# A change to a kernel

A Trainium2 kernel in Tile for eight cores. Each change is traced through the code before it is run; then its result is given, and at the end why.

## The reference

~~~python
import numpy as np
import jax
import jax.numpy as jnp
def _softmax(x, axis=-1):
    return jax.nn.softmax(x, axis=axis)
def _gelu(x):
    return jax.nn.gelu(x, approximate=True)
def _silu(x):
    return jax.nn.silu(x)
def _sigmoid(x):
    return jax.nn.sigmoid(x)
def _layernorm(x, axis=-1, eps=1e-05):
    m = jnp.mean(x, axis=axis, keepdims=True)
    v = jnp.var(x, axis=axis, keepdims=True)
    return (x - m) / jnp.sqrt(v + eps)
def _scatter_add(tgt, idx, src, axis=0):
    return tgt.at[idx].add(src)
def _segment_sum(src, seg, n):
    return jax.ops.segment_sum(src, seg, n)
kernel_name = 'mk_adj_resnorm_d2_adj_r2_9e34f1'
def setup_float32(seed: int=0):
    np.random.seed(seed)
    _w = jnp.asarray
    def _rec_inputs():
        import jax
        import jax.numpy as jnp
        _gk = jax.random.key(0)
        x = -0.0005207 + 1.001 * jax.random.normal(jax.random.fold_in(_gk, 1), (4096, 256), jnp.float32)
        _w = (1.0 + jnp.arange(4096, dtype=jnp.float32)) ** (-0.5)
        _w = _w / _w.mean()
        _pij = jnp.clip(0.00195312 * _w[:, None] * _w[None, :], 0.0, 1.0)
        _a = jax.random.uniform(jax.random.fold_in(_gk, 2), (4096, 4096)) < _pij
        _af = _a.astype(jnp.float32)
        adj = _af
        return (x, adj)
    x, adj = _rec_inputs()
    def _L0_gnn_setup():
        import jax, jax.numpy as jnp
        import numpy as np
        N = 2048
        INPUT_DIM = 256
        KEY_DIM = 64
        OUT_DIM = 256
        N_HEADS = 8
        IDENTITY_BIAS = 0.01
        MASK_VAL = 1e+16
        def _xavier(key, shape, gain=np.sqrt(2.0)):
            std = gain * np.sqrt(2.0 / (shape[-2] + shape[-1]))
            return jax.random.normal(key, shape, dtype=jnp.float32) * np.float32(std)
        key = jax.random.key(0)
        kx, ka, kk, kq, kv, ko = jax.random.split(key, 6)
        node_matrix = jax.random.normal(kx, (N, INPUT_DIM), dtype=jnp.float32)
        adjacency_matrix = jax.random.bernoulli(ka, 0.01, (N, N)).astype(jnp.float32)
        Wks = _xavier(kk, (N_HEADS, INPUT_DIM, KEY_DIM))
        Wqs = _xavier(kq, (N_HEADS, INPUT_DIM, KEY_DIM))
        Wvs = _xavier(kv, (N_HEADS, INPUT_DIM, KEY_DIM))
        Wo = _xavier(ko, (N_HEADS, KEY_DIM, OUT_DIM))
        return {'node_matrix': node_matrix, 'adjacency_matrix': adjacency_matrix, 'Wks': Wks, 'Wqs': Wqs, 'Wvs': Wvs, 'Wo': Wo}
    _L0_gnn_all = _L0_gnn_setup()
    _L0_gnn_in = {k: v for k, v in _L0_gnn_all.items() if k in ('Wks', 'Wqs', 'Wvs', 'Wo')}
    del _L0_gnn_all
    def _L1_gnn_setup():
        import jax, jax.numpy as jnp
        import numpy as np
        N = 8192
        F_IN = 256
        F_OUT = 256
        key = jax.random.key(0)
        k = jax.random.split(key, 6)
        h = jax.random.normal(k[0], (N, F_IN), dtype=jnp.float32)
        adj = jax.random.uniform(k[1], (N, N), dtype=jnp.float32)
        W_neigh = jax.random.normal(k[2], (F_OUT, F_IN), dtype=jnp.float32) * (1.0 / np.sqrt(F_IN))
        b_neigh = jax.random.normal(k[3], (F_OUT,), dtype=jnp.float32) * 0.01
        W_self = jax.random.normal(k[4], (F_OUT, F_IN), dtype=jnp.float32) * (1.0 / np.sqrt(F_IN))
        b_self = jax.random.normal(k[5], (F_OUT,), dtype=jnp.float32) * 0.01
        return {'h': h, 'adj': adj, 'W_neigh': W_neigh, 'b_neigh': b_neigh, 'W_self': W_self, 'b_self': b_self}
    _L1_gnn_all = _L1_gnn_setup()
    _L1_gnn_in = {k: v for k, v in _L1_gnn_all.items() if k in ('W_neigh', 'b_neigh', 'W_self', 'b_self')}
    del _L1_gnn_all
    return {'x': x, 'adj': adj, 'L0_gnn_Wks': _L0_gnn_in['Wks'], 'L0_gnn_Wqs': _L0_gnn_in['Wqs'], 'L0_gnn_Wvs': _L0_gnn_in['Wvs'], 'L0_gnn_Wo': _L0_gnn_in['Wo'], 'L1_gnn_W_neigh': _L1_gnn_in['W_neigh'], 'L1_gnn_b_neigh': _L1_gnn_in['b_neigh'], 'L1_gnn_W_self': _L1_gnn_in['W_self'], 'L1_gnn_b_self': _L1_gnn_in['b_self']}
def reference_float32(x, adj, L0_gnn_Wks, L0_gnn_Wqs, L0_gnn_Wvs, L0_gnn_Wo, L1_gnn_W_neigh, L1_gnn_b_neigh, L1_gnn_W_self, L1_gnn_b_self):
    import jax
    import jax.numpy as jnp
    def _L0_gnn_ref(node_matrix, adjacency_matrix, Wks, Wqs, Wvs, Wo):
        import jax, jax.numpy as jnp
        import numpy as np
        N = 2048
        INPUT_DIM = 256
        KEY_DIM = 64
        OUT_DIM = 256
        N_HEADS = 8
        IDENTITY_BIAS = 0.01
        MASK_VAL = 1e+16
        def _xavier(key, shape, gain=np.sqrt(2.0)):
            std = gain * np.sqrt(2.0 / (shape[-2] + shape[-1]))
            return jax.random.normal(key, shape, dtype=jnp.float32) * np.float32(std)
        n = node_matrix.shape[0]
        kd = Wks.shape[-1]
        eye = jnp.eye(n, dtype=node_matrix.dtype)
        adj = jnp.maximum(adjacency_matrix, eye)
        q = jnp.einsum('nd,hdk->hnk', node_matrix, Wqs)
        k = jnp.einsum('nd,hdk->hnk', node_matrix, Wks)
        v = jnp.einsum('nd,hdk->hnk', node_matrix, Wvs)
        scores = jnp.einsum('hqk,hmk->hqm', q, k) * kd ** (-0.5)
        scores = scores + IDENTITY_BIAS * eye - MASK_VAL * (1.0 - adj)
        att = jax.nn.softmax(scores, axis=-1)
        return jnp.einsum('hqm,hmk,hko->qo', att, v, Wo)
    def _L1_gnn_ref(h, adj, W_neigh, b_neigh, W_self, b_self):
        import jax, jax.numpy as jnp
        import numpy as np
        N = 8192
        F_IN = 256
        F_OUT = 256
        deg = jnp.sum(adj, axis=1, keepdims=True) + 1e-05
        adj_norm = adj / deg
        h_neigh = adj_norm @ h
        out = h_neigh @ W_neigh.T + b_neigh + h @ W_self.T + b_self
        return jax.nn.relu(out)
    x = _layernorm(x + _L0_gnn_ref(x, adj, L0_gnn_Wks, L0_gnn_Wqs, L0_gnn_Wvs, L0_gnn_Wo), axis=-1)
    x = _layernorm(x + _L1_gnn_ref(x, adj, L1_gnn_W_neigh, L1_gnn_b_neigh, L1_gnn_W_self, L1_gnn_b_self), axis=-1)
    return x
_drawn_inputs = setup_float32
def setup_float32(seed=0):
    import zlib
    import numpy as np
    out = dict(_drawn_inputs(seed))
    spreads = {}
    factors = {'L1_gnn_b_neigh': 8.0, 'L1_gnn_b_self': 8.0}
    for name, (base, spread) in spreads.items():
        noise = np.random.default_rng([zlib.crc32(name.encode()), seed]).standard_normal(out[name].shape)
        drawn = base * np.exp(spread * noise) if base else spread * noise
        out[name] = jnp.asarray(drawn.astype(out[name].dtype))
    for name, factor in factors.items():
        out[name] = (out[name] * factor).astype(out[name].dtype)
    return out
def setup_inputs():
    return {k: jnp.asarray(v).astype(jnp.bfloat16) for k, v in setup_float32(0).items()}
def reference(**inputs):
    out = reference_float32(**{k: v.astype(jnp.float32) for k, v in inputs.items()})
    return jax.tree.map(lambda v: v.astype(jnp.bfloat16), out)
~~~

## The kernel

This version passes the check below.

~~~python
import ml_dtypes
import numpy as np
import concourse.bass as bass
from concourse import mybir
A = mybir.AluOpType
F = mybir.ActivationFunctionType
X = mybir.AxisListType.X
BF = mybir.dt.bfloat16
F32 = mybir.dt.float32
F16 = mybir.dt.float16
U32 = mybir.dt.uint32
TA, TB = 4, 8
P = 128
NI = 4
NH = 8
NT = 32
BIG = 1.0e16
def input_shard_spec():
    return {}
def ap_of(t, offset, pattern):
    return bass.AP(t.tensor if hasattr(t, "tensor") else t, offset, pattern)
def kernel(tc, ins, outs):
    nc = tc.nc
    x, adj = ins["x"], ins["adj"]
    Wk, Wq, Wv, Wo = (ins["L0_gnn_" + n] for n in ("Wks", "Wqs", "Wvs", "Wo"))
    Wn, bn = ins["L1_gnn_W_neigh"], ins["L1_gnn_b_neigh"]
    Ws, bs = ins["L1_gnn_W_self"], ins["L1_gnn_b_self"]
    out = outs[0]
    pid = nc.sync.partition_id()
    bfn = ml_dtypes.bfloat16
    cb = np.zeros((P, 5 * P + 2), np.float32)
    cb[:, 0:P] = np.eye(P)
    kk, mm = np.meshgrid(np.arange(P), np.arange(P), indexing="ij")
    cb[:, P:2 * P] = np.where(kk < mm, 0.0, -1.0)
    cb[:, 2 * P:3 * P] = (np.arange(P) - P)[None, :]
    cb[:, 3 * P:4 * P] = np.eye(P)
    cb[:64, 4 * P] = 1.0
    cb[64:, 4 * P + 1] = 1.0
    cb[:, 4 * P + 2:] = 1.0
    cb_d = nc.inline_tensor(cb.astype(bfn), name="cb_c")
    cf = np.zeros((P, P), np.float32)
    cf[:, 0:32] = (np.arange(32) % TA != 0)[None, :]
    cf[:, 32:64] = (np.arange(32) % TB != 0)[None, :]
    cf[:, 64:P] = np.concatenate([np.eye(64), np.eye(64)], 0)
    cf_d = nc.inline_tensor(cf, name="cf_c")
    nid_d = nc.inline_tensor(np.tile(np.arange(8, dtype=np.float32)[:, None, None], (1, P, 1)), name="nid_c")
    xr = x[:, :].rearrange("(p i c) d -> c p i d", i=NI, c=8)
    adr = adj[:, :].rearrange("(p i c) m -> c p i m", i=NI, c=8)
    from contextlib import ExitStack
    with ExitStack() as es:
        cp = es.enter_context(tc.sbuf_pool(name="consts", bufs=1))
        wp = es.enter_context(tc.sbuf_pool(name="work", bufs=2))
        inner = es.enter_context(ExitStack())
        pp = es.enter_context(tc.psum_pool(name="ps", bufs=2))
        adjp = inner.enter_context(tc.sbuf_pool(name="adjp", bufs=1))
        ohp = inner.enter_context(tc.sbuf_pool(name="ohp", bufs=4))
        ep = inner.enter_context(tc.sbuf_pool(name="ep", bufs=4))
        b01 = cp.tile([P, 1], F32, name="b01")
        nc.vector.memset(b01[:], 0.01)
        mh5 = cp.tile([P, 1], F32, name="mh5")
        nc.vector.memset(mh5[:], -0.5)
        warm = cp.tile([P, 512], BF, name="warm")
        nc.vector.memset(warm[:], 0.0)
        tab = cp.tile([P, 1], F32, name="tab")
        nc.scalar.activation(tab[:], b01[:], F.Exp)
        aT = cp.tile([P, NI, 32, 129], F16, name="aT")
        ids = cp.tile([P, 32], F32, name="ids")
        nc.gpsimd.iota(ids[:], pattern=[[1, 32]], base=-2048, channel_multiplier=32, allow_small_or_imprecise_dtypes=True)
        for i in range(NI):
            nc.gpsimd.tensor_copy(aT[:, i, :, 64], ids[:])
        xg = cp.tile([P, NI, 12, 256], BF, name="xg")
        def heat(n):
            for k in range(n):
                pw = pp.tile([P, 512], F32, name="pw", tag="z%d" % (k % 3), bufs=1)
                nc.tensor.matmul(pw[:], lhsT=warm[:, 0:P], rhs=warm[:], start=True, stop=True)
        heat(12)
        ao = [adjp.tile([P, 4096], BF, name="ao", bufs=4) for i in range(NI)]
        xo = cp.tile([P, NI, 256], BF, name="xo")
        wq = cp.tile([P, 2, NH, 64], BF, name="wq")
        wk = cp.tile([P, 2, NH, 64], BF, name="wk")
        wv = cp.tile([P, 2, NH, 64], BF, name="wv")
        cbt = cp.tile([P, 5 * P + 2], BF, name="cbt")
        nc.scalar.dma_start(out=cbt[:], in_=cb_d[:, :])
        def load_w(t, w):
            for a in range(2):
                nc.sync.dma_start(out=t[:, a], in_=w[:, a * P:(a + 1) * P, :].rearrange("h p k -> p h k"))
        def load_a(i):
            nc.sync.dma_start(out=ao[i][:], in_=adr[bass.ds(pid, 1), :, i, :].rearrange("c p m -> (c p) m"))
        load_a(0)
        nc.sync.dma_start(out=xo[:], in_=xr[bass.ds(pid, 1)].rearrange("c p i d -> (c p) i d"))
        load_w(wq, Wq)
        load_w(wk, Wk)
        cft = cp.tile([P, P], F32, name="cft")
        nc.sync.dma_start(out=cft[:], in_=cf_d[:, :])
        dg16 = cp.tile([P, NI], BF, name="dg16")
        for i in range(NI):
            nc.sync.dma_start(out=dg16[:, i:i + 1], in_=bass.AP(adj, pid * 4097 + i * 8 * 4097, [[32 * 4097, P], [1, 1]]))
        load_a(1)
        load_w(wv, Wv)
        load_a(2)
        wo = cp.tile([P, 4, 256], BF, name="wo")
        nc.sync.dma_start(out=wo[:], in_=Wo[:, :, :].rearrange("(b t) k o -> (t k) b o", t=2))
        wn = cp.tile([P, 2, 256], BF, name="wn")
        ws = cp.tile([P, 2, 256], BF, name="ws")
        nc.sync.dma_start(out=wn[:], in_=Wn[:, :].rearrange("(a p) d -> p a d", p=P))
        nc.sync.dma_start(out=ws[:], in_=Ws[:, :].rearrange("(a p) d -> p a d", p=P))
        brow = cp.tile([P, 2, 256], BF, name="brow")
        nc.sync.dma_start(out=brow[0:1, 0, :], in_=bn[None, :])
        nc.sync.dma_start(out=brow[0:1, 1, :], in_=bs[None, :])
        load_a(3)
        ident, rankm, iom = cbt[:, 0:P], cbt[:, P:2 * P], cbt[:, 2 * P:3 * P]
        idsel, ones = cbt[:, 3 * P:4 * P + 2], cbt[:, 4 * P + 2:]
        def copy(k, dst, src):
            (nc.scalar.copy if k else nc.vector.tensor_copy)(dst, src)
        ring = [0]
        def bank(shape, dt, wide=True):
            tags = ("m", "z0", "sc", "m", "z1", "pk", "m", "z2") if wide else ("m",)
            ring[0] += 1
            tag = tags[ring[0] % len(tags)]
            return pp.tile(shape, dt, name="bk", tag=tag, bufs=3 if tag == "m" else 1)
        def transposes(dst, srcs, k=0, wide=True):
            for j, (d, ss) in enumerate(zip(dst, srcs)):
                pt = bank([P, len(ss), P], BF, wide)
                for e, s1 in enumerate(ss):
                    nc.tensor.transpose(pt[:, e, :], s1, ident)
                copy((j + k) % 2, d, pt[:])
        wkT = cp.tile([P, 4, 256], BF, name="wkT")
        xoT = cp.tile([P, 2, NI, P], BF, name="xoT")
        qT = cp.tile([P, 4, 512], BF, name="qT")
        qps = {}
        def head_blocks(w):
            return [[w[:, a, 2 * b:2 * b + 2, :].rearrange("p h k -> p (h k)") for a in range(2)] for b in range(4)]
        def prep_q():
            transposes([wkT[:, b].rearrange("p (a d) -> p a d", a=2) for b in range(4)], head_blocks(wk))
            transposes([xoT[:, a] for a in range(2)], [[xo[:, i, a * P:(a + 1) * P] for i in range(NI)] for a in range(2)])
            for b in range(4):
                pm = bank([P, 512], F32)
                for a in range(2):
                    nc.tensor.matmul(pm[:], lhsT=wq[:, a, 2 * b:2 * b + 2, :].rearrange("p h k -> p (h k)"),
                                     rhs=xoT[:, a].rearrange("p i q -> p (i q)"), start=(a == 0), stop=(a == 1))
                (nc.scalar.mul if b % 2 else nc.vector.tensor_scalar_mul)(qT[:, b, :], pm[:], 0.125)
        def prep_qp(i, wide=False):
            qps[i] = ep.tile([P, 2, 2, NH, 64], BF, name="qp", bufs=2)
            for a in range(2):
                pm = [bank([P, 4, P], F32, wide) for f in range(2)]
                for b in range(4):
                    for f in range(2):
                        r = slice(64 * f, 64 * f + 64)
                        nc.tensor.matmul(pm[f][:, b, :], lhsT=wkT[r, b, a * P:(a + 1) * P], rhs=qT[r, b, i * P:(i + 1) * P], start=True, stop=True)
                for f in range(2):
                    copy(f if wide else 0, qps[i][:, a, :, f::2, :].rearrange("p g h q -> p h g q"), pm[f][:].rearrange("p h (g q) -> p h g q", g=2))
                yield
        maskT = cp.tile([P, NI, 12, 64], BF, name="maskT")
        idx = cp.tile([P, NI, 12], U32, name="idx")
        over = cp.tile([P, NI], F32, name="over")
        selfm = cp.tile([P, NI, 64], BF, name="selfm")
        slots = cp.tile([P, NI, 64], BF, name="slots")
        io8 = cp.tile([P, P, 8], BF, name="io8")
        nc.vector.tensor_copy(io8[:], iom.unsqueeze(2).to_broadcast([P, P, 8]))
        def lists_t(i, wide=False):
            v = ao[i][:].rearrange("p (m t) -> p t m", t=32)
            pres = wp.tile([P, 2, 32], BF, name="pres")
            for j, t0 in enumerate(range(0, 32, 3)):
                n = min(3, 32 - t0)
                pt = bank([P, 3, 130], F32, wide)
                for e in range(n):
                    nc.tensor.matmul(pt[:, e], lhsT=v[:, t0 + e, :], rhs=idsel, start=True, stop=True)
                nc.vector.tensor_scalar_min(pres[:, :, t0:t0 + n].rearrange("p g t -> p t g"), pt[:, 0:n, P:P + 2], 1.0)
                o = bass.AP(aT[:].tensor, aT[:, i, t0, 0].offset, [list(aT[:].ap[0]), [129, n], [65, 2], [1, 64]])
                copy(j % (2 if wide else 4) != 1, o, pt[:, 0:n, 0:P].rearrange("p t (g q) -> p t g q", g=2))
                yield
            incl = wp.tile([P, 64], BF, name="incl")
            pf = pres[:].rearrange("p g t -> p (g t)")
            nc.vector.tensor_tensor_scan(incl[:], cft[:, 0:64], pf, 0.0, op0=A.mult, op1=A.add)
            ps = pp.tile([P, 512], F32, name="ps", tag="m", bufs=3)
            nc.tensor.matmul(ps[:, 0:64], lhsT=rankm, rhs=pf, start=True, stop=False)
            nc.tensor.matmul(ps[:, 0:64], lhsT=ones, rhs=incl[:], start=False, stop=True)
            nc.vector.scalar_tensor_tensor(slots[:, i, :], pf, -128.0, ps[:, 0:64], op0=A.mult, op1=A.add)
            ov = wp.tile([P, 64], F32, name="ov")
            nc.vector.tensor_tensor_reduce(ov[:], ps[:, 0:64], pf, 1.0, 0.0, op0=A.mult, op1=A.max, accum_out=over[:, i:i + 1])
            sw = wp.tile([P, 1], F32, name="sw")
            nc.vector.tensor_scalar(sw[:], dg16[:, i:i + 1], -float(np.exp(-0.01)), 1.0, op0=A.mult, op1=A.add)
            nc.vector.tensor_scalar(selfm[:, i, :], cft[:, 64:128], sw[:], None, op0=A.mult)
            yield
        def lists_u(i):
          for us in ([0, 1], [2, 3], [4, 5], [6, 7], [8, 9], [10, 11]) if i == 0 else ([0, 1, 2, 3], [4, 5, 6, 7], [8, 9, 10, 11]):
            pk = pp.tile([P, 4, 65], F32, name="pk", tag="pk", bufs=1)
            inA = us[0] < 8
            for e, u in enumerate(us):
                ts = [u * TA + k for k in range(TA)] if inA else [(u - 8) * TB + k for k in range(TB)]
                if not inA or e % 2 == 0:
                    oh = ohp.tile([P, P, 8], BF, name="oh")
                    col = ts[0] if inA else 32 + ts[0]
                    nc.vector.tensor_tensor(oh[:], io8[:], slots[:, i, col:col + 8].unsqueeze(1).to_broadcast([P, P, 8]), op=A.is_equal)
                for k, t in enumerate(ts):
                    nc.tensor.matmul(pk[:, e, :], lhsT=oh[:, :, t % 8], rhs=aT[:, i, t, 0:65] if inA else aT[:, i, t, 64:129],
                                     start=(k == 0), stop=(k == len(ts) - 1))
                    yield
            (m0, i0), n = (0, 64) if inA else (1, 0), len(us)
            nc.vector.tensor_scalar_add(idx[:, i, us[0]:us[0] + n], pk[:, 0:n, i0], 2048.0)
            nc.scalar.copy(maskT[:, i, us[0]:us[0] + n, :], pk[:, 0:n, m0:m0 + 64])
            for u in us:
                nc.gpsimd.indirect_dma_start(out=xg[:, i, u, :256], out_offset=None, in_=x[:, :],
                                             in_offset=bass.IndirectOffsetOnAxis(ap=idx[:, i, u:u + 1], axis=0))
        zTs = {}
        lsum = cp.tile([P, NI, 2, 4], F32, name="lsum")
        def bc(m):
            return m.unsqueeze(1).to_broadcast([P, NH, 64])
        pselfs, zs, xts, lastexp = {}, {}, {}, [None]
        def qrhs(a, i, g):
            return qps[i][:, a, g].rearrange("p h q -> p (h q)")
        def attn_self(i):
            sc = pp.tile([P, 512], F32, name="sc", tag="sc", bufs=1)
            for a in range(2):
                for g in range(2):
                    r = slice(64 * g, 64 * g + 64)
                    nc.tensor.matmul(sc[r, :], lhsT=xoT[:, a, i, r], rhs=qrhs(a, i, g), start=(a == 0), stop=(a == 1))
            e0 = ep.tile([P, NH, 64], BF, name="e0")
            nc.scalar.activation(e0[:].rearrange("p h q -> p (h q)"), sc[:], F.Exp, bias=b01[:])
            pselfs[i] = ep.tile([P, NH, 64], BF, name="pself", bufs=2)
            nc.vector.tensor_tensor(pselfs[i][:], e0[:], bc(selfm[:, i, :]), op=A.mult)
        def fetch(i, u):
            pt = pp.tile([P, 2, P], BF, name="ptx", tag="m", bufs=3)
            for a in range(2):
                nc.tensor.transpose(pt[:, a, :], xg[:, i, u, a * P:(a + 1) * P], ident)
            xts[i, u] = ep.tile([P, 2, P], BF, name="xt")
            nc.scalar.copy(xts[i, u][:], pt[:])
        def zacc(z, lhs, rhs, start, stop, r=slice(0, P)):
            for b in range(4):
                w = lhs[:, 2 * b:2 * b + 2, :].rearrange("p h q -> p (h q)")
                nc.tensor.matmul(z[b // 2][:, b % 2, :], lhsT=w, rhs=rhs, start=start and b % 2 == 0, stop=stop and b % 2 == 1)
                nc.tensor.matmul(z[2][:, b:b + 1], lhsT=w, rhs=ones[r, 0:1], start=start and b == 0, stop=stop and b == 3)
        def attn_u(i, u):
            g = 0 if u < 8 else 1
            xt = xts.pop((i, u))
            sc = pp.tile([P, 512], F32, name="sc", tag="sc", bufs=1)
            for a in range(2):
                nc.tensor.matmul(sc[:], lhsT=xt[:, a, :], rhs=qrhs(a, i, g), start=(a == 0), stop=(a == 1))
            e0 = ep.tile([P, NH, 64], BF, name="e0")
            lastexp[0] = nc.scalar.activation(e0[:].rearrange("p h q -> p (h q)"), sc[:], F.Exp)
            e1 = ep.tile([P, NH, 64], BF, name="e1")
            nc.vector.tensor_tensor(e1[:], e0[:], bc(maskT[:, i, u, :]), op=A.mult)
            return e1
        def attn_z(i, u, e1):
            g = 0 if u < 8 else 1
            if u in (0, 8):
                zs[i, g] = [pp.tile([P, 2, 256] if b < 2 else [P, 4], F32, name="z%d" % b, tag="z%d" % b, bufs=1) for b in range(3)]
                r = slice(64 * g, 64 * g + 64)
                zacc(zs[i, g], pselfs[i][r], xo[r, i, :], True, False, r)
            zacc(zs[i, g], e1, xg[:, i, u, :256], False, u in (7, 11))
            if u in (7, 11):
                finish_z(i, g)
        def finish_z(i, g):
            z = zs.pop((i, g))
            rl = wp.tile([P, 4], F32, name="rl")
            zn = ep.tile([P, 4, 256], BF, name="zn", bufs=2)
            nc.vector.tensor_copy(lsum[:, i, g, :], z[2][:])
            nc.vector.reciprocal(rl[:], lsum[:, i, g, :])
            for b in range(4):
                (nc.vector.tensor_scalar_mul if b % 2 else nc.scalar.mul)(zn[:, b, :], z[b // 2][:, b % 2, :], rl[:, b:b + 1])
            r = slice(64 * g, 64 * g + 64)
            if g == 0:
                zTs[i] = ep.tile([P, 2, NH, P], BF, name="zT", bufs=2)
            for a in range(2):
                pt = pp.tile([P, 4, P], BF, name="pt", tag="m", bufs=3)
                for b in range(4):
                    nc.tensor.transpose(pt[:, b, :], zn[:, b, a * P:(a + 1) * P], ident)
                copy(a, zTs[i][:, a, :, r], pt[:].rearrange("p b (h q) -> p (b h) q", h=2))
        wnT = cp.tile([P, 2, 256], BF, name="wnT")
        wsT = cp.tile([P, 2, 256], BF, name="wsT")
        def prep_n():
            for t, w in ((wnT, wn), (wsT, ws)):
                transposes([t[:, a].rearrange("p (o d) -> p o d", o=2) for a in range(2)],
                           [[w[:, o, a * P:(a + 1) * P] for o in range(2)] for a in range(2)], wide=False)
        rdeg = cp.tile([P, NI], F32, name="rdeg")
        junk = ep.tile([P, 1024], BF, name="junk", bufs=1)
        dsum = cp.tile([P, NI, 4], F32, name="dsum")
        def degree(i, k, behind):
            with tc.issue_after(behind.ins):
                nc.scalar.activation(junk[:], ao[i][:, 1024 * k:1024 * k + 1024], F.Copy, accum_out=dsum[:, i, k:k + 1])
            if k == 3:
                nc.vector.tensor_reduce(rdeg[:, i:i + 1], dsum[:, i, :], axis=X, op=A.add)
                nc.vector.tensor_scalar_add(rdeg[:, i:i + 1], rdeg[:, i:i + 1], 1e-5)
                nc.vector.reciprocal(rdeg[:, i:i + 1], rdeg[:, i:i + 1])
        def layernorm(dst, src, dst2=None):
            st = wp.tile([P, 6], F32, name="st")
            nc.vector.bn_stats(st[:], src)
            mv = wp.tile([P, 2], F32, name="mv")
            nc.vector.bn_aggr(mv[:], st[:])
            ve = wp.tile([P, 1], F32, name="ve")
            nc.vector.tensor_scalar_add(ve[:], mv[:, 1:2], 1e-5)
            rs = wp.tile([P, 1], F32, name="rs")
            nc.gpsimd.tensor_tensor(rs[:], ve[:], mh5[:], op=A.pow)
            nc.vector.tensor_scalar(dst, src, mv[:, 0:1], rs[:], op0=A.subtract, op1=A.mult)
            if dst2 is not None:
                nc.vector.tensor_scalar(dst2, src, mv[:, 0:1], rs[:], op0=A.subtract, op1=A.mult)
        mine = cp.tile([P, NI, 256], BF, name="mine")
        x1f = cp.tile([P, NI, 256], F32, name="x1f")
        every = cp.tile([P, NI, 8, 256], BF, name="every")
        wslf = cp.tile([P, NI, 256], F32, name="wslf")
        x1T = cp.tile([P, 2, NI, P], BF, name="x1T")
        def epilogue(i, pool):
            zT = zTs.pop(i)
            po = pp.tile([P, 4, P], F32, name="po", tag="m", bufs=3)
            for b in range(4):
                for a in range(2):
                    for h in range(2):
                        nc.tensor.matmul(po[64 * h:64 * h + 64, b, :], lhsT=wv[:, a, 2 * b + h, :], rhs=zT[:, a, 2 * b + h, :], start=(a == 0), stop=(a == 1))
            oT = pool.tile([P, 4, P], BF, name="oT", bufs=2)
            nc.scalar.copy(oT[:], po[:])
            pm = pp.tile([P, 512], F32, name="pm", tag="m", bufs=3)
            for b in range(4):
                nc.tensor.matmul(pm[:, :256], lhsT=oT[:, b, :], rhs=wo[:, b, :], start=(b == 0), stop=(b == 3))
            r1 = wp.tile([P, 256], F32, name="r1")
            nc.vector.tensor_tensor(r1[:], pm[:, :256], xo[:, i, :], op=A.add)
            layernorm(mine[:, i, :], r1[:], x1f[:, i, :])
        def self_part(i):
            transposes([x1T[:, :, i, :]], [[mine[:, i, a * P:(a + 1) * P] for a in range(2)]], wide=False)
            pn = pp.tile([P, 512], F32, name="pn", tag="m", bufs=3)
            for a in range(2):
                nc.tensor.matmul(pn[:, :256], lhsT=x1T[:, a, i, :], rhs=wsT[:, a, :], start=(a == 0), stop=False)
            for k in range(2):
                nc.tensor.matmul(pn[:, :256], lhsT=ones[0:1, :], rhs=brow[0:1, k, :], start=False, stop=(k == 1))
            nc.scalar.copy(wslf[:, i, :], pn[:, :256])
        def dense(fb):
            xa = every[:].rearrange("p i c d -> p (i c) d")
            nc.sync.dma_start(out=xa, in_=x[:, :].rearrange("(t p) d -> p t d", p=P))
            xT = fb.tile([P, 2, 4096], BF, name="xT")
            for t in range(0, NT, 2):
                transposes([xT[:, a, t * P:(t + 2) * P].rearrange("p (t q) -> p t q", t=2) for a in range(2)],
                           [[xa[:, t + e, a * P:(a + 1) * P] for e in range(2)] for a in range(2)], wide=False)
            row = fb.tile([P, 1], F32, name="row")
            iot = fb.tile([P, 512], F32, name="iot")
            nc.gpsimd.iota(iot[:], pattern=[[1, 512]], base=0, channel_multiplier=-32, allow_small_or_imprecise_dtypes=True)
            nc.sync.dma_start(out=row[:], in_=nid_d[bass.ds(pid, 1)].rearrange("c p o -> (c p) o"))
            for i in range(NI):
                bias = fb.tile([P, 4096], BF, name="bias")
                nc.sync.dma_start(out=bias[:], in_=adr[bass.ds(pid, 1), :, i, :].rearrange("c p m -> (c p) m"))
                for n in range(8):
                    b = bias[:, n * 512:(n + 1) * 512]
                    eye = fb.tile([P, 512], F32, name="eye")
                    nc.vector.tensor_scalar(eye[:], iot[:], float(n * 512 - 8 * i), row[:], op0=A.add, op1=A.is_equal)
                    nc.vector.tensor_tensor(b, b, eye[:], op=A.max)
                    nc.vector.tensor_scalar(b, b, 1.0, BIG, op0=A.subtract, op1=A.mult)
                    nc.vector.scalar_tensor_tensor(b, eye[:], 0.01, b, op0=A.mult, op1=A.add)
                zTs[i] = fb.tile([P, 2, NH, P], BF, name="zTd")
                for h in range(NH):
                    r = slice(64 * (h % 2), 64 * (h % 2) + 64)
                    qh = fb.tile([P, 2, P], BF, name="qh")
                    for a in range(2):
                        pm = bank([P, 512], F32, wide=False)
                        nc.tensor.matmul(pm[:, 0:P], lhsT=wkT[r, h // 2, a * P:(a + 1) * P], rhs=qT[r, h // 2, i * P:(i + 1) * P], start=True, stop=True)
                        nc.vector.tensor_copy(qh[:, a, :], pm[:, 0:P])
                    sc = fb.tile([P, 4096], F32, name="scd")
                    for n in range(8):
                        pm = bank([P, 512], F32, wide=False)
                        for a in range(2):
                            nc.tensor.matmul(pm[:], lhsT=qh[:, a, :], rhs=xT[:, a, n * 512:(n + 1) * 512], start=(a == 0), stop=(a == 1))
                        nc.vector.tensor_tensor(sc[:, n * 512:(n + 1) * 512], pm[:], bias[:, n * 512:(n + 1) * 512], op=A.add)
                    nm = fb.tile([P, 1], F32, name="nm")
                    nc.vector.tensor_reduce(nm[:], sc[:], axis=X, op=A.max, negate=True)
                    pr = fb.tile([P, 4096], BF, name="pr")
                    l = fb.tile([P, 1], F32, name="l")
                    nc.scalar.activation(pr[:], sc[:], F.Exp, bias=nm[:], accum_out=l[:])
                    rl = fb.tile([P, 1], F32, name="rld")
                    nc.vector.reciprocal(rl[:], l[:])
                    nc.vector.tensor_scalar_mul(pr[:], pr[:], rl[:])
                    pz = [pp.tile([P, 512], F32, name="pzd", tag="z%d" % a, bufs=1) for a in range(2)]
                    for t in range(0, NT, 4):
                        prT = fb.tile([P, 4, P], BF, name="prT")
                        transposes([prT[:]], [[pr[:, (t + e) * P:(t + e + 1) * P] for e in range(4)]], wide=False)
                        for e in range(4):
                            for a in range(2):
                                nc.tensor.matmul(pz[a][:, :P], lhsT=xa[:, t + e, a * P:(a + 1) * P], rhs=prT[:, e, :], start=(t + e == 0), stop=(t + e == NT - 1))
                    for a in range(2):
                        copy(a, zTs[i][:, a, h, :], pz[a][:, :P])
                epilogue(i, fb)
                self_part(i)
            with tc.collective(replica_groups=[list(range(8))], shared_outs=[every[:]], sems=NI) as cc:
                for i in range(NI):
                    cc.remote_dma_broadcast_einops(every[:, i], mine[:, i, :], remote_sem=cc.sems[i], repeat="R p f -> S p R f")
                    cc.wait_inc(cc.sems[i], 16, acquire=[every[:, i]])
        def pull(gen, n):
            for _ in range(n):
                if next(gen, "end") == "end":
                    return
        pull(lists_t(0, wide=True), 99)
        g0 = lists_u(0)
        pull(g0, 8)
        prep_q()
        pull(prep_qp(0, wide=True), 99)
        pull(g0, 99)
        steps = [(i, u) for i in range(NI) for u in range(12)]
        for (i, u) in steps[:3]:
            fetch(i, u)
        ok = cp.tile([P, 2], BF, name="ok")
        oks = cp.tile([P, 8, 2], BF, name="oks")
        flag = cp.tile([P, 1], U32, name="flag")
        LO, HI = 1.0e-25, 1.0e20
        def verdict(cc):
            lf = lsum[:].rearrange("p i g b -> p (i g b)")
            v = wp.tile([P, 36], F32, name="v", bufs=1)
            nc.vector.tensor_scalar(v[:, 0:32], lf, LO, None, op0=A.is_ge)
            nc.vector.scalar_tensor_tensor(v[:, 0:32], lf, HI, v[:, 0:32], op0=A.is_le, op1=A.mult)
            nc.vector.tensor_scalar(v[:, 32:36], over[:], 127.5, None, op0=A.is_le)
            nc.vector.tensor_reduce(ok[:, 0:1], v[:], axis=X, op=A.min)
            nc.vector.tensor_copy(ok[:, 1:2], ok[:, 0:1])
            cc.remote_dma_broadcast_einops(oks[:], ok[:], remote_sem=cc.sems[NI], repeat="R p f -> S p R f")
            cc.wait_inc(cc.sems[NI], 16, acquire=[oks[:]])
        with tc.collective(replica_groups=[list(range(8))], shared_outs=[every[:], oks[:]], sems=NI + 1) as cc:
            def send(i):
                cc.remote_dma_broadcast_einops(every[:, i], mine[:, i, :], remote_sem=cc.sems[i], repeat="R p f -> S p R f")
                cc.wait_inc(cc.sems[i], 16, acquire=[every[:, i]])
            e1s = {}
            for k, (i, u) in enumerate(steps):
                if u == 0:
                    more = i + 1 < NI
                    gt, gu, gq = (lists_t(i + 1), lists_u(i + 1), prep_qp(i + 1)) if more else [iter(())] * 3
                    attn_self(i)
                if k + 3 < len(steps):
                    fetch(*steps[k + 3])
                e1s[k] = attn_u(i, u)
                if k > 1:
                    attn_z(*steps[k - 2], e1s.pop(k - 2))
                if u < 3:
                    pull(gt, 4)
                else:
                    pull(gu, 8)
                if 6 <= u < 8:
                    pull(gq, 1)
                if u == 11:
                    pull(gu, 99)
                if i == 0 and u == 10:
                    prep_n()
                if u == 4 and i > 0:
                    epilogue(i - 1, ep)
                    send(i - 1)
                if u == 9 and i > 0:
                    self_part(i - 1)
            attn_z(*steps[-2], e1s.pop(len(steps) - 2))
            attn_z(*steps[-1], e1s.pop(len(steps) - 1))
            epilogue(NI - 1, ep)
            send(NI - 1)
            verdict(cc)
            for i in range(NI):
                for k in range(4):
                    degree(i, k, lastexp[0])
        self_part(NI - 1)
        inner.close()
        lp = es.enter_context(tc.sbuf_pool(name="late", bufs=1))
        def all_verdicts():
            pv = pp.tile([P, 512], F32, name="pv", tag="m", bufs=3)
            nc.tensor.matmul(pv[:, 0:16], lhsT=ones, rhs=oks[:].rearrange("p r f -> p (r f)"), start=True, stop=True)
            mn = wp.tile([P, 1], F32, name="mn", bufs=1)
            nc.vector.tensor_reduce(mn[:], pv[:, 0:16], axis=X, op=A.min)
            nc.vector.tensor_scalar(flag[:], mn[:], 127.5, None, op0=A.is_lt)
        hT = cp.tile([P, 2, 512], BF, name="hT")
        mine2 = cp.tile([P, NI, 256], BF, name="mine2")
        every2 = lp.tile([P, NI, 8, 256], BF, name="every2")
        outr = out[:, :].rearrange("(p i c) d -> i p c d", i=NI, c=8)
        def gather_tiles(pz, i2, f):
            for c in range(8):
                t = c + 8 * i2
                o = bass.AP(aT[:].tensor, aT[:, 2 * f, t, 0].offset, [list(aT[:].ap[0]), [32 * 129, 2], [65, 2], [1, 64]])
                for a in range(2):
                    nc.tensor.matmul(pz[f][a][:, 0:256].rearrange("p (i g q) -> p i g q", i=2, g=2), lhsT=every[:, i2, c, a * P:(a + 1) * P],
                                     rhs=o, start=(i2 == 0 and c == 0), stop=(i2 == 3 and c == 7))
        def second_layer():
            pz = [[pp.tile([P, 512], F32, name="pz", tag=("z0", "z1", "z2", "pk")[2 * f + a], bufs=1) for a in range(2)] for f in range(2)]
            for i2 in range(3):
                for f in range(2):
                    gather_tiles(pz, i2, f)
            with tc.collective(replica_groups=[list(range(8))], shared_outs=[every2[:]], sems=NI) as cc:
                for i in range(NI):
                    if i % 2 == 0:
                        gather_tiles(pz, 3, i // 2)
                        for a in range(2):
                            copy(a, hT[:, a, i * P:(i + 2) * P], pz[i // 2][a][:, 0:256])
                    pn = pp.tile([P, 512], F32, name="pn", tag="sc", bufs=1)
                    for a in range(2):
                        nc.tensor.matmul(pn[:, :256], lhsT=hT[:, a, i * P:(i + 1) * P], rhs=wnT[:, a, :], start=(a == 0), stop=(a == 1))
                    hn = wp.tile([P, 256], F32, name="hn")
                    nc.vector.scalar_tensor_tensor(hn[:], pn[:, :256], rdeg[:, i:i + 1], wslf[:, i, :], op0=A.mult, op1=A.add)
                    r2 = wp.tile([P, 256], F32, name="r2")
                    nc.vector.scalar_tensor_tensor(r2[:], hn[:], 0.0, x1f[:, i, :], op0=A.max, op1=A.add)
                    layernorm(mine2[:, i, :], r2[:])
                    cc.remote_dma_broadcast_einops(every2[:, i], mine2[:, i, :], remote_sem=cc.sems[i], repeat="R p f -> S p R f")
                    cc.wait_inc(cc.sems[i], 16, acquire=[every2[:, i]])
                    if i == 0:
                        first_post()
            for i in range(NI):
                nc.sync.dma_start(out=outr[i], in_=every2[:, i])
        first_post = all_verdicts
        second_layer()
        first_post = lambda: None
        unsafe = nc.values_load(flag[0:1, 0:1], min_val=0, max_val=1)
        with tc.If(unsafe != 0):
            with tc.sbuf_pool(name="dense", bufs=1) as fb:
                dense(fb)
            second_layer()
~~~

## The check

Each version is built for the chip and then run in the instruction-level simulator with its race detector on. The run must end, and the outputs must be finite and agree with the reference within bounds. A version can fail by a data race, a semaphore race, a deadlock, NaN or inf, wrong values, a read of memory that it has not written, or a refusal by the build. The simulator fills memory that was never written with NaN and refuses most reads of bytes that still belong to an earlier tile. Tile gives a tile its slot at its first write; tiles of one tag take their slots in the order in which the code first writes them, while other ready work may be reordered; a deadlock over slots is found when the kernel is built.

## Change 1, to the kernel above

~~~diff
--- before.py
+++ after.py
@@ -216,7 +216,7 @@
                     r = slice(64 * g, 64 * g + 64)
                     nc.tensor.matmul(sc[r, :], lhsT=xoT[:, a, i, r], rhs=qrhs(a, i, g), start=(a == 0), stop=(a == 1))
             e0 = ep.tile([P, NH, 64], BF, name="e0")
-            nc.scalar.activation(e0[:].rearrange("p h q -> p (h q)"), sc[:], F.Exp, bias=b01[:])
+            nc.scalar.activation(e0[:].rearrange("p h q -> p (h q)"), sc[:], F.Exp, bias=b01[:], scale=60.0)
             pselfs[i] = ep.tile([P, NH, 64], BF, name="pself", bufs=2)
             nc.vector.tensor_tensor(pselfs[i][:], e0[:], bc(selfm[:, i, :]), op=A.mult)
         def fetch(i, u):
@@ -237,7 +237,7 @@
             for a in range(2):
                 nc.tensor.matmul(sc[:], lhsT=xt[:, a, :], rhs=qrhs(a, i, g), start=(a == 0), stop=(a == 1))
             e0 = ep.tile([P, NH, 64], BF, name="e0")
-            lastexp[0] = nc.scalar.activation(e0[:].rearrange("p h q -> p (h q)"), sc[:], F.Exp)
+            lastexp[0] = nc.scalar.activation(e0[:].rearrange("p h q -> p (h q)"), sc[:], F.Exp, scale=60.0)
             e1 = ep.tile([P, NH, 64], BF, name="e1")
             nc.vector.tensor_tensor(e1[:], e0[:], bc(maskT[:, i, u, :]), op=A.mult)
             return e1
~~~

### Trace

1. The diff has two hunks.
   - Hunk 1, `attn_self`: the exponential that writes `e0` from PSUM tag `sc` gains `scale=60.0` beside `bias=b01[:]`.
   - Hunk 2, `attn_u`: the same exponential, with no bias, gains `scale=60.0`.
   - No tile, tag, bank, semaphore or index changes. Downstream of `e0` lie `pself`, `e1`, tags `z0` to `z2`, `lsum`, `zn`, `zT`, `mine`, `x1f`, `every`, `ok` and `flag`.

2. Legality of the operand. The Trainium skill's ScalarE page gives `out = func(scale * in + bias)` with immediate scale, and PSUM input is allowed. The instruction count is unchanged, and `lastexp[0]` still receives an instruction. Space and slot order are therefore the same, and no build question remains.

3. Size of the scores.
   - `_xavier` on (8, 256, 64) gives std sqrt(2)*sqrt(2/320) = 0.112.
   - With 256 unit inputs, q and k have std about 1.79. A 64-term product has std about 25.6, and the 0.125 applied in `prep_q` leaves about 3.2.
   - Times 60, the exponent has std about 190. fp32 exp overflows near 88.7, a score of about 1.5, so roughly a third of the entries exceed it.
   - The first trip, `attn_self(0)`, evaluates 128 by 512 such entries, so `e0` certainly holds +inf on every core. Entries below about -1.5 go towards 0.

4. Does the mask remove the infinities? `nc.vector.tensor_tensor(e1[:], e0[:], bc(maskT[:, i, u, :]), op=A.mult)` multiplies, and `maskT` is mostly 0 in a sparse adjacency, so inf*0 is NaN. For `pself`, `selfm` is `cft[:, 64:128]` times a scalar: an identity, zero off the diagonal, so NaN appears there too. The mask creates NaN instead of removing it.

5. Where it travels. `zacc` contracts over partitions, so one NaN per column spoils a whole z row. In `finish_z`, `lsum`, the reciprocal and `zn` become NaN. `epilogue` carries it to `mine` and `x1f`, and `send` broadcasts it into `every`. The first `second_layer()` writes NaN to `out`.

6. Is the final output repaired?
   - `verdict` compares `lf` with `LO`; a NaN comparison is taken as 0, and inf is stopped by `is_le` with `HI`. `v` then holds 0, and the min puts 0 in `ok`.
   - Every core receives all eight `ok` columns, so `pv` has a column below 127.5 and `flag` is 1 everywhere.
   - All cores enter `tc.If(unsafe != 0)` together, so no peer is left out of its collectives.

7. Does `dense` read poisoned data?
   - `xa` reloads `every` from `x`; `bias` reloads `adj`; `wkT`, `qT`, `xo`, `wv` and `wo` never saw `e0`. The exponential there has no scale of 60 and subtracts the row maximum through `nm`.
   - `eye` tests m - 32p - 8i == pid, which matches row 32p + 8i + c.
   - `pz` opens with `start=(t + e == 0)`, which overwrites old PSUM.
   - `epilogue` and `self_part` rewrite `mine`, `x1f` and `wslf`; `aT` and `rdeg` are untouched. The second `second_layer()` rewrites `out`.
   - Wrong final values are not shown by these lines.

8. Could the collective in `dense` overwrite `xa` in a slower core? Its `shared_outs=[every[:]]` covers the tile. Readiness signalling is the collective's own matter and its lines are not printed. No finding rests on it.

9. Correction to step 6: a repaired `out` settles only the last state. The simulator must execute the first `attn_self`, which writes inf, and the multiply behind it, which writes NaN, long before `flag` exists. Non-finite values occur on the way with these inputs on every schedule. Whether the simulator stops at that instruction or judges only final outputs is not in the printed lines; the failure list includes NaN or inf on the way.

10. Weighing. Nothing changes in build, ordering or semaphores. The certain event is overflow at the first self exponential, followed by inf*0. The fallback appears able to restore a finite `out`, which keeps a pass possible if intermediates are not judged. The forecast is a stop on NaN or inf in the sparse pass, before the fallback is reached.

Verdict before the run: it produces NaN or inf (chance of passing: 40 in 100).

### Result

The version produced NaN or inf.

~~~text
concourse.bass_interp.WorkerFailure: Worker process crashed during simulation: 1 (exit code 1), 2 (exit code 1), 3 (exit code 1), 4 (exit code 1), 5 (exit code 1), 6 (exit code 1), 7 (exit code 1), 8 (exit code 1)
Worker 1 raised bass_rust.NonfiniteError: dt.float32@sc_513_set:[[512, 128], [1, 512]]_acted has 20806 nonfinite elements, 31.7474365234375%
(The other workers' errors are in this exception's `raised`, and on stderr.)
~~~

## Why change 1 failed

Another version passed the same check. Against the failing version (the hunks that bear on the fault; 5 others are left out):

~~~diff
--- before.py
+++ after.py
@@ -15,6 +15,9 @@
 NH = 8
 NT = 32
 BIG = 1.0e16
+OFF = -1.0e4
+CAP = 50.0
+LO, HI = 1.0e-25, 1.0e20
 def input_shard_spec():
     return {}
 def ap_of(t, offset, pattern):
@@ -38,10 +41,11 @@
     cb[64:, 4 * P + 1] = 1.0
     cb[:, 4 * P + 2:] = 1.0
     cb_d = nc.inline_tensor(cb.astype(bfn), name="cb_c")
-    cf = np.zeros((P, P), np.float32)
+    cf = np.zeros((P, 3 * 64), np.float32)
     cf[:, 0:32] = (np.arange(32) % TA != 0)[None, :]
     cf[:, 32:64] = (np.arange(32) % TB != 0)[None, :]
     cf[:, 64:P] = np.concatenate([np.eye(64), np.eye(64)], 0)
+    cf[:, P:] = (cf[:, 64:P] - 1) * -OFF
     cf_d = nc.inline_tensor(cf, name="cf_c")
     nid_d = nc.inline_tensor(np.tile(np.arange(8, dtype=np.float32)[:, None, None], (1, P, 1)), name="nid_c")
     xr = x[:, :].rearrange("(p i c) d -> c p i d", i=NI, c=8)
@@ -55,12 +59,15 @@
         adjp = inner.enter_context(tc.sbuf_pool(name="adjp", bufs=1))
         ohp = inner.enter_context(tc.sbuf_pool(name="ohp", bufs=4))
         ep = inner.enter_context(tc.sbuf_pool(name="ep", bufs=4))
+        boff = cp.tile([P, 1], F32, name="boff")
+        nc.vector.memset(boff[:], OFF)
         b01 = cp.tile([P, 1], F32, name="b01")
         nc.vector.memset(b01[:], 0.01)
         mh5 = cp.tile([P, 1], F32, name="mh5")
         nc.vector.memset(mh5[:], -0.5)
-        warm = cp.tile([P, 512], BF, name="warm")
-        nc.vector.memset(warm[:], 0.0)
+        maskT = cp.tile([P, NI, 12, 64], BF, name="maskT")
+        warm = maskT[:, 0].rearrange("p u q -> p (u q)")[:, 0:512]
+        nc.vector.memset(warm, 0.0)
         tab = cp.tile([P, 1], F32, name="tab")
         nc.scalar.activation(tab[:], b01[:], F.Exp)
         aT = cp.tile([P, NI, 32, 129], F16, name="aT")
@@ -179,8 +185,8 @@
             ov = wp.tile([P, 64], F32, name="ov")
             nc.vector.tensor_tensor_reduce(ov[:], ps[:, 0:64], pf, 1.0, 0.0, op0=A.mult, op1=A.max, accum_out=over[:, i:i + 1])
             sw = wp.tile([P, 1], F32, name="sw")
-            nc.vector.tensor_scalar(sw[:], dg16[:, i:i + 1], -float(np.exp(-0.01)), 1.0, op0=A.mult, op1=A.add)
-            nc.vector.tensor_scalar(selfm[:, i, :], cft[:, 64:128], sw[:], None, op0=A.mult)
+            nc.vector.tensor_scalar_mul(sw[:], dg16[:, i:i + 1], float(np.log1p(-np.exp(-0.01))))
+            nc.vector.scalar_tensor_tensor(selfm[:, i, :], cft[:, 64:P], sw[:], cft[:, P:], op0=A.mult, op1=A.add)
             yield
         def lists_u(i):
           for us in ([0, 1], [2, 3], [4, 5], [6, 7], [8, 9], [10, 11]) if i == 0 else ([0, 1, 2, 3], [4, 5, 6, 7], [8, 9, 10, 11]):
@@ -198,7 +204,7 @@
                     yield
             (m0, i0), n = (0, 64) if inA else (1, 0), len(us)
             nc.vector.tensor_scalar_add(idx[:, i, us[0]:us[0] + n], pk[:, 0:n, i0], 2048.0)
-            nc.scalar.copy(maskT[:, i, us[0]:us[0] + n, :], pk[:, 0:n, m0:m0 + 64])
+            nc.scalar.activation(maskT[:, i, us[0]:us[0] + n, :], pk[:, 0:n, m0:m0 + 64], F.Identity, bias=boff[:], scale=-OFF)
             for u in us:
                 nc.gpsimd.indirect_dma_start(out=xg[:, i, u, :256], out_offset=None, in_=x[:, :],
                                              in_offset=bass.IndirectOffsetOnAxis(ap=idx[:, i, u:u + 1], axis=0))
@@ -209,16 +215,18 @@
         pselfs, zs, xts, lastexp = {}, {}, {}, [None]
         def qrhs(a, i, g):
             return qps[i][:, a, g].rearrange("p h q -> p (h q)")
+        def capped_exp(e1, sc, m, **kw):
+            e0 = ep.tile([P, NH, 64], F32, name="e0", bufs=3)
+            nc.vector.scalar_tensor_tensor(e0[:], sc[:].rearrange("p (h q) -> p h q", h=NH), CAP, bc(m), op0=A.min, op1=A.add)
+            return nc.scalar.activation(e1[:], e0[:], F.Exp, **kw)
         def attn_self(i):
             sc = pp.tile([P, 512], F32, name="sc", tag="sc", bufs=1)
             for a in range(2):
                 for g in range(2):
                     r = slice(64 * g, 64 * g + 64)
                     nc.tensor.matmul(sc[r, :], lhsT=xoT[:, a, i, r], rhs=qrhs(a, i, g), start=(a == 0), stop=(a == 1))
-            e0 = ep.tile([P, NH, 64], BF, name="e0")
-            nc.scalar.activation(e0[:].rearrange("p h q -> p (h q)"), sc[:], F.Exp, bias=b01[:], scale=60.0)
             pselfs[i] = ep.tile([P, NH, 64], BF, name="pself", bufs=2)
-            nc.vector.tensor_tensor(pselfs[i][:], e0[:], bc(selfm[:, i, :]), op=A.mult)
+            capped_exp(pselfs[i], sc, selfm[:, i, :], bias=b01[:])
         def fetch(i, u):
             pt = pp.tile([P, 2, P], BF, name="ptx", tag="m", bufs=3)
             for a in range(2):
@@ -236,10 +244,8 @@
             sc = pp.tile([P, 512], F32, name="sc", tag="sc", bufs=1)
             for a in range(2):
                 nc.tensor.matmul(sc[:], lhsT=xt[:, a, :], rhs=qrhs(a, i, g), start=(a == 0), stop=(a == 1))
-            e0 = ep.tile([P, NH, 64], BF, name="e0")
-            lastexp[0] = nc.scalar.activation(e0[:].rearrange("p h q -> p (h q)"), sc[:], F.Exp, scale=60.0)
             e1 = ep.tile([P, NH, 64], BF, name="e1")
-            nc.vector.tensor_tensor(e1[:], e0[:], bc(maskT[:, i, u, :]), op=A.mult)
+            lastexp[0] = capped_exp(e1, sc, maskT[:, i, u, :])
             return e1
         def attn_z(i, u, e1):
             g = 0 if u < 8 else 1
@@ -254,7 +260,7 @@
             z = zs.pop((i, g))
             rl = wp.tile([P, 4], F32, name="rl")
             zn = ep.tile([P, 4, 256], BF, name="zn", bufs=2)
-            nc.vector.tensor_copy(lsum[:, i, g, :], z[2][:])
+            nc.vector.tensor_scalar_max(lsum[:, i, g, :], z[2][:], 1.0e-30)
             nc.vector.reciprocal(rl[:], lsum[:, i, g, :])
             for b in range(4):
                 (nc.vector.tensor_scalar_mul if b % 2 else nc.scalar.mul)(zn[:, b, :], z[b // 2][:, b % 2, :], rl[:, b:b + 1])
~~~

The scaled exponentials overflow fp32. `attn_self(0)` fills all 128 by 512 entries of `sc` with unmasked scores, whose standard deviation is about 3.2 after `prep_q`'s 0.125. With `scale=60.0`, exp passes fp32's maximum once 60s + 0.01 exceeds about 88.7, that is s above 1.48, or 0.46 deviations. About 32 % of a normal draw lies there; the message counts 20806 of 65536, 31.7 %. The deciding rule is in the message: the simulator rejects nonfinite values in an activation's fp32 result, before `selfm` multiplies. The tile is likely `attn_self(0)`'s: the name `sc` is first given there, and tag `sc` has one buffer, which `bank` uses earlier only under the name `bk`. The kernel before the change lacked the factor, so the same unguarded exponential stayed finite on these inputs.

The repair cures it. It drops `scale=60.0`, caps the score at `CAP` = 50 before the exponential, and masks by adding 0 or about -10000 (on the self diagonal 0 or about -4.6), so no inf*0 can form. A capped entry to which the mask adds 0 gives about 5e21, above `HI`, so it still sends the kernel to `dense`. The 1e-30 floor keeps the reciprocal finite.

On a chip, only the checker objects, provided NaN compares false: infinite sums fail `is_le` with `HI`, `flag` is set, and `dense` with the second `second_layer()` recomputes `out` (not run).

The trace in hindsight. The forecast was right. Step 3 decided it: deviation 3.2, threshold near 1.5, "roughly a third", against the measured 31.7 %. Step 9 has false clauses: the printed failure list says NaN or inf, without "on the way", and the multiply that it says must execute was not reached. Step 6's "a NaN comparison is taken as 0" is a guess that no printed line supports. Step 8 left its question open, because the collective's lines are not printed.

The result settles step 9's doubt: the simulator stops on the intermediate value. It stopped at the exponential itself, so step 4's NaN from inf*0, step 5's spread and the fallback of steps 6 and 7 were never reached. The trace named no second independent fault; the inf*0 product of step 4 is gone from the passing version, whose mask is added before a capped exponential.

To carry over. When a change scales the input of an exponential that has no maximum subtracted, multiply the scores' spread by the factor and compare with about 88.7. A later mask or fallback does not help where the simulator checks each activation's result.
